# A change to a kernel

A Trainium2 kernel in raw Bass. Each change is traced through the code before it is run; then its result is given, and at the end why.

## The inputs

The reference program's inputs, by name, type and shape:

~~~text
x: float32 [1250, 1024]
src: int32 [20000]
dst: int32 [20000]
L0_gnn_ln_in_g: float32 [1024]
L0_gnn_ln_in_b: float32 [1024]
L0_gnn_W1: float32 [1024, 512]
L0_gnn_b1: float32 [512]
L0_gnn_W2: float32 [512, 256]
L0_gnn_b2: float32 [256]
L0_gnn_layer_Wa: float32 [3, 256, 256]
L0_gnn_layer_ba: float32 [3, 256]
L0_gnn_layer_Wb: float32 [3, 256, 256]
L0_gnn_layer_bb: float32 [3, 256]
L0_gnn_layer_ng: float32 [3, 256]
L0_gnn_layer_nb: float32 [3, 256]
L0_gnn_Wd1: float32 [256, 512]
L0_gnn_bd1: float32 [512]
L0_gnn_Wd2: float32 [512, 1024]
L0_gnn_bd2: float32 [1024]
L0_gnn_out_g: float32 [1024]
L0_gnn_out_b: float32 [1024]
L1_gnn_W_self0: float32 [1024, 1024]
L1_gnn_W_neigh0: float32 [1024, 1024]
L1_gnn_b0: float32 [1024]
L1_gnn_W_self1: float32 [1024, 1024]
L1_gnn_W_neigh1: float32 [1024, 1024]
L1_gnn_b1: float32 [1024]
~~~

## The kernel

This version passes the check below. Parts that the changes do not touch are left out, as marked.

~~~python
import concourse.bass as bass
from concourse import mybir
ALU = mybir.AluOpType
ACT = mybir.ActivationFunctionType
AX = mybir.AxisListType
F32 = mybir.dt.float32
F32R = mybir.dt.float32r
BF16 = mybir.dt.bfloat16
F16 = mybir.dt.float16
I32 = mybir.dt.int32
N, E = 1250, 20000
D, H, B, LAYERS = 1024, 512, 256, 3
NT = 125
T = N // NT
EC = 125
C = E // EC
PAIRS = T // 2
KD, KH, KB = D // 128, H // 128, B // 128
CH = 418
NCH = -(-N // CH)
NW = CH * NCH
EPS = 1e-5
HALVES = ((0, 0), (0, 1), (1, 0))
EXACT_COUNTS = 2 ** 12
EP = 80
DW = 50
WINDOWS = N // DW
KEYS = DW * T
GROUP = 2 * NT // DW
STATIC = 7
VISITS = STATIC + 1
VW = WINDOWS * VISITS
def raw(ap):
    return ap.bitcast(F32)
class Map:
    def __init__(self, nc, start):
        self.nc, self.at = nc, start
    def __call__(self, name, shape, dt):
# ... lines 39 to 42 left out
        self.at += -(-size // 32) * 32
        return t
def newton_rstd(dve, done, count, rstd, var_eps, root, scratch):
    dve.reciprocal(rstd, root).then_inc(done, 1)
    dve.wait_ge(done, count + 1)
    dve.tensor_tensor(scratch, rstd, rstd, ALU.mult).then_inc(done, 1)
    dve.wait_ge(done, count + 2)
    dve.tensor_tensor(scratch, scratch, var_eps, ALU.mult).then_inc(done, 1)
    dve.wait_ge(done, count + 3)
    dve.tensor_scalar(scratch, scratch, -0.5, 1.5, ALU.mult, ALU.add).then_inc(done, 1)
    dve.wait_ge(done, count + 4)
    dve.tensor_tensor(rstd, rstd, scratch, ALU.mult).then_inc(done, 1)
    dve.wait_ge(done, count + 5)
def carry_waits(eng, carried):
    eng.sem_inc(carried, 1)
def norm_stats(dve, step, count, stats, mean_var, var_eps, var_ready, halves, carried):
    for h, half in enumerate(halves):
        dve.bn_stats(stats[:, h, :], half).then_inc(step, 1)
    dve.wait_ge(step, count + len(halves))
    carry_waits(dve, carried)
    dve.bn_aggr(mean_var, stats).then_inc(step, 1)
    dve.wait_ge(step, count + len(halves) + 1)
    dve.tensor_scalar(var_eps, mean_var[:, 1:2], EPS, None, ALU.add).then_inc(var_ready, 1)
def norm_shift(dve, shift, mean_var, rstd, norm_ready):
    dve.scalar_tensor_tensor(out=shift, in0=mean_var[:, 0:1], scalar=-1.0, in1=rstd,
                             op0=ALU.mult, op1=ALU.mult).then_inc(norm_ready, 1)
def exact_counts(pe, max_degree, products):
    with pe.If(max_degree < EXACT_COUNTS):
        products(lambda ap: ap)
    with pe.Else():
        products(raw)
def graph_block(nc, block, sem, io, s):
    RING, HT, NE = 12, T // 2, NT + 1
# ... lines 76 to 93 left out
    z1_mm, z1_relu, z1_hi, z1_split = sem("z1_mm"), sem("z1_relu"), sem("z1_hi"), sem("z1_split")
    at_stored, eye_added = [sem("at_stored0"), sem("at_stored1")], sem("eye_added")
    padded, places_set = sem("padded"), sem("places_set")
    at = Map(nc, s.work_at)
# ... lines 98 to 132 left out
    weighted = at("weighted", [128, 2, C], F32)
    reach = at("reach", [128, 2], F32)
    cols = at("range_cols", [128, 2], F32)
    row = at("range_row", [128, 3 * PAIRS + WINDOWS], F32)
    trips = at("trips", [128, PAIRS], F32)
    pick = at("pick", [128, 2, VW], F32)
    assert at.at <= s.wide_at + 8 * NW * KH
    ps_counts, ps_x, ps_z1 = s.banks[0:GROUP], s.banks[5:7], [s.banks[b] for b in (7, 5, 6, 7)]
    def node_cols(p, n=2):
        return slice(2 * p * NT, 2 * p * NT + n * NT)
    def rows_slot(p, u):
        return 1 if u else 2 * (p % 2)
    def tile_halves(p):
        return [(0, 2 * p), (1, 2 * p + 1)] if p % 2 == 0 else [(1, 2 * p), (0, 2 * p + 1)]
    def window_visits(p):
        return slice(p * GROUP, (p + 1) * GROUP)
    @block.sync
    def _(sp):
        sp.dma_start(dst_i[0:EP, :, :].rearrange("p j e -> p (j e)"), io["dst_chunks"]).then_inc(dst_in, 16)
        sp.dma_start(s.ident[:, :], io["ident"]).then_inc(table_in, 16)
        sp.dma_start(table[0:EP, :], io["range_table"]).then_inc(table_in, 16)
        sp.dma_start(src_i[0:EP, :, :].rearrange("p j e -> p (j e)"), io["src_chunks"]).then_inc(src_in, 16)
        sp.dma_start(visit_ids[0:1, :, :].rearrange("p g v -> p (g v)"), io["visit_ids"]).then_inc(visit_in, 16)
        sp.dma_start(iota[:, :], io["iota"]).then_inc(visit_in, 16)
        sp.dma_start(offsets[:, :, :, :].rearrange("p q g v -> p (q g v)"), io["key_offsets"].to_broadcast([128, 2 * VW]))\
          .then_inc(visit_in, 16)
        for to, name in ((s.ln_gb[:, :, :], "ln_gb"), (s.biases[:, :], "biases")):
            sp.dma_start(to, io[name]).then_inc(consts_in, 16)
        for n in range(KD // 2 + 1):
            unit = io["W1_pairs"][n, :, :] if n < KD // 2 else io["w_units"][0, :, :]
            sp.dma_start(w_f32[n][:, :], unit).then_inc(w_in[min(n // 2, 1)], 16)
        def load_rows(p):
            for u in range(2):
                sp.wait_ge(xhat_ready, 2 * p + u - 1)
                t = 2 * p + u
                sp.dma_start(x_rows[u][:, :], io["x"][t * NT:t * NT + 128, :]).then_inc(x_in[u], 16)
        load_rows(1)
        for p in range(PAIRS):
            if p + 2 < PAIRS:
                load_rows(p + 2)
            sp.wait_ge(counts_out, 2 * GROUP * (p + 1))
            if p >= 2:
                sp.wait_ge(eye_added, 2 * (p - 1))
            for t in (2 * p, 2 * p + 1):
                sp.dma_start(io["at_dram"][t, :, :, :], raw(s.at_[:, :, t * NT:(t + 1) * NT])).then_inc(at_stored[p % 2], 16)
        s.at_landed = [(at_stored[u], 32 * ((PAIRS + 1 - u) // 2)) for u in range(2)]
    @block.scalar
    def _(act):
        def take_root(p):
            act.wait_ge(var_ready, p + 1)
            act.activation(root[0:NT, :], var_eps[0:NT, :], ACT.Sqrt).then_inc(root_ready, 1)
        def normalize(p, u):
            t = 2 * p + u
            act.wait_ge(norm_ready, p + 1)
            act.wait_ge(x_in[u], 16 * (p + 1))
            if p > 0:
                act.wait_ge(xhat_read, t - 1)
            act.activation(xhat[u][0:NT, :], x_rows[u][0:NT, :], ACT.Identity, bias=shift[0:NT, u:u + 1],
                           scale=rstd[0:NT, u:u + 1]).then_inc(xhat_ready, 1)
        def affine(p, u):
            t = 2 * p + u
            act.wait_ge(xhat_read, t + 1)
            if t > 0:
                act.wait_ge(xt_split, t)
            for k in range(KD):
                act.activation(xt_f32[:, k, :], ps_x[k // 4][:, (k % 4) * NT:(k % 4 + 1) * NT], ACT.Identity,
                               bias=s.ln_gb[:, 1, k:k + 1], scale=s.ln_gb[:, 0, k:k + 1]).then_inc(xt_affine, 1)
            act.wait_ge(xt_affine, KD * (t + 1))
            if p + u > 1:
                act.wait_ge(z1_mm, KH * (p + u - 1))
            act.activation(xt[:, rows_slot(p, u), 0, :, 0:NT], xt_f32[:, :, :], ACT.Copy).then_inc(xt_hi, 1)
        def w1_high(n):
            hi = (w1[:, 0, 2 * n:2 * n + 2, :].rearrange("p k m -> p (k m)") if n < KD // 2 else s.wring[:, 0, 0, :])
            act.wait_ge(w_in[min(n // 2, 1)], 32 + 16 * min(n // 2, 1))
            act.activation(hi, w_f32[n][:, :], ACT.Copy).then_inc(w_hi, 1)
        def read_counts(p):
            with act.Fori(0, 2) as i:
                for j in range(GROUP):
                    g = GROUP * p + j
                    act.wait_ge(hot_free, GROUP * (STATIC * (p + 1) - 1) + j + 1)
                    act.activation(raw(s.at_[:, bass.ds(i * HT, HT), g * DW:(g + 1) * DW]),
                                   ps_counts[j][:, 0:KEYS].rearrange("p (d k) -> p k d", k=T)[:, bass.ds(i * HT, HT), :],
                                   ACT.Copy).then_inc(counts_out, 1)
        def relu(p, m):
            act.wait_ge(z1_mm, KH * p + m + 1)
            if m == 0 and p > 0:
                act.wait_ge(z1_split, p)
            act.activation(z1_f32[:, m, :], ps_z1[m][:, 0:2 * NE], ACT.Relu,
                           bias=s.biases[:, m:m + 1]).then_inc(z1_relu, 1)
        for u in range(2):
            act.dma_start(x_rows[u][:, :], io["x"][u * NT:u * NT + 128, :]).then_inc(x_in[u], 16)
# ... lines 224 to 230 left out
        for p in range(PAIRS):
# ... lines 232 to 256 left out
            hi.then_inc(z1_hi, 1)
    @block.gpsimd
    def _(pool):
        def add_eye(p):
            pool.wait_ge(at_stored[p % 2], 32 * (p // 2 + 1))
            with pool.Fori(2 * p, 2 * p + 2) as t:
                block_t = raw(s.at_[0:NT, bass.ds(t, 1), bass.ds(t * NT, NT)]).rearrange("p a n -> p (a n)")
                pool.tensor_tensor(block_t, block_t, s.ident[0:NT, 0:NT], ALU.add).then_inc(eye_added, 1)
        pool.memset(hot_src[:, :, :], 1.0).then_inc(places_set, 1)
        pool.memset(more_src[:, :, :], 1.0).then_inc(places_set, 1)
        pool.memset(raw(xt[:, :, :, :, NT:NE]).rearrange("p s h k n -> p (s h k n)"), 0.0).then_inc(places_set, 1)
        pool.wait_ge(src_in, 16)
        pool.tensor_copy(src_f[0:EP, :, :], src_i[0:EP, :, :]).then_inc(edge_step, 1)
        pool.wait_ge(edge_step, 1)
        pool.tensor_scalar(part[0:EP, :, :], src_f[0:EP, :, :], 1.0 / NT, 0.5 / NT - 0.5, ALU.mult, ALU.add)\
            .then_inc(edge_step, 1)
        pool.wait_ge(edge_step, 2)
        pool.tensor_scalar(part[0:EP, :, :], part[0:EP, :, :], float(3 * 2 ** 22), None, ALU.add).then_inc(edge_step, 1)
        pool.wait_ge(edge_step, 3)
        pool.tensor_scalar(part[0:EP, :, :], part[0:EP, :, :], float(-3 * 2 ** 22), None, ALU.add).then_inc(edge_step, 1)
        pool.wait_ge(edge_step, 4)
        pool.wait_ge(dst_cast, 1)
        pool.tensor_scalar(keys[0][0:EP, :, :], dst_f[0:EP, :, :], float(T), None, ALU.mult).then_inc(edge_step, 1)
        pool.wait_ge(edge_step, 5)
        pool.tensor_tensor(keys[0][0:EP, :, :], keys[0][0:EP, :, :], part[0:EP, :, :], ALU.add).then_inc(keys_ready, 1)
        pool.tensor_scalar(part[0:EP, :, :], part[0:EP, :, :], float(-NT), None, ALU.mult).then_inc(edge_step, 1)
        pool.wait_ge(edge_step, 6)
        pool.tensor_tensor(keys[1][0:EP, :, :], src_f[0:EP, :, :], part[0:EP, :, :], ALU.add).then_inc(keys_ready, 1)
        pool.wait_ge(trips_ready, 1)
        pool.tensor_scalar(trips[0:1, 0:1], row[0:1, 0:1], 1.0, None, ALU.add).then_inc(trips_known, 1)
        for p in range(1, PAIRS):
            pool.wait_ge(trips_known, p)
            pool.tensor_tensor(trips[0:1, p:p + 1], trips[0:1, p - 1:p], row[0:1, p:p + 1], ALU.add).then_inc(trips_known, 1)
        pool.wait_ge(trips_known, PAIRS)
        pool.tensor_copy(trips_i[0:1, :], trips[0:1, :]).then_inc(trips_known, 1)
        pool.memset(raw(s.at_[:, :, N:NW]), 0.0).then_inc(padded, 1)
        for p in range(PAIRS):
            add_eye(p)
        pool.wait_ge(z1_split, 1)
        for hl in range(2):
            pool.memset(raw(s.wide[:, hl, :, N:NW]), 0.0).then_inc(padded, 1)
        pool.wait_ge(padded, 3)
    @block.vector
    def _(dve):
        def statistics(p):
# ... lines 302 to 323 left out
        def more(p, first_trip, last_trip):
            own = window_visits(p)
            with dve.Fori(first_trip, last_trip) as trip:
                dve.tensor_scalar(visits[0:EP, own], visits[0:EP, own], 1.0, None, ALU.add).then_inc(more_visit, 1)
                dve.wait_ge(more_visit, trip)
                dve.tensor_scalar(more_pick[0:EP, 0, :], visits[0:EP, own], chunk_ids[0:EP, 0:1], None, ALU.is_equal)
                dve.tensor_scalar(more_pick[0:EP, 1, :], visits[0:EP, own], chunk_ids[0:EP, 1:2], None, ALU.is_equal)\
                   .then_inc(more_picked, 1)
                dve.wait_ge(more_free, trip)
# ... lines 333 to 341 left out
                dve.wait_ge(more_picks, trip)
                dve.tensor_tensor(tab[0:EC, :, own, STATIC],
                                  ps_z1[0][0:EC, 0:2 * GROUP].rearrange("p (q g) -> p q g", q=2),
                                  offsets[0:EC, :, own, STATIC], ALU.subtract).then_inc(more_tab, 1)
        def norm_low(p, u):
            t = 2 * p + u
# ... lines 348 to 460 left out
        z1_low(PAIRS - 1)
    @block.tensor
    def _(pe):
        def turn_norm(p, u):
# ... lines 465 to 480 left out
        def choose(out, width, chosen):
            for q in range(2):
                for j in range(2):
                    mm = pe.matmul(out[0:EC, q * width:(q + 1) * width], keys[q][0:EP, j, :], chosen(j),
                                   start=(j == 0), stop=(j == 1))
            return mm
        def more(p, first_trip, last_trip):
            with pe.Fori(first_trip, last_trip) as trip:
                pe.wait_ge(more_picked, trip)
                if p > 0:
# ... lines 491 to 497 left out
        def dense(p):
            pe.wait_ge(xt_split, 2 * p + 2)
            if p == 0:
                pe.wait_ge(w_ready, KD // 2)
            own = slice(p % 2, p % 2 + 2)
            for m in range(KH):
                if m == 3:
# ... lines 505 to 507 left out
                for k in range(KD):
                    for q, (a, b) in enumerate(HALVES):
                        mm = pe.matmul(ps_z1[m][:, 0:2 * NE], w1[:, a, k, m * 128:(m + 1) * 128],
                                       xt[:, own, b, k, :], start=(k == 0 and q == 0), stop=(k == KD - 1 and q == 2))
                mm.then_inc(z1_mm, 1)
        pe.sem_inc(more_free, 1)
# ... lines 514 to 554 left out
def encoder_block(nc, block, sem, io, s):
# ... lines 556 to 590 left out
    UNITS = UNIT_B1 + LAYERS - 1
    SLOT = [0, 1, 0, 1, 0]
    FREED = [0, 0, 1, 2, 3]
    ZC = KB * NCH
    TILES = [0] + [min(T, (c + 1) * CH // NT) for c in range(NCH)]
    GROUPS = list(zip(TILES, TILES[1:]))
    ROOTS = len(GROUPS)
    assert GROUPS == [(0, 3), (3, 6), (6, 10)]
    Z0 = ZC
    ZD = Z0 + ZC * LAYERS
    def chunk(j):
        return j % KB, slice((j // KB) * CH, (j // KB + 1) * CH)
    def over_layers(eng, layer):
        with eng.Fori(0, LAYERS - 1) as i:
            layer(i, False)
        layer(LAYERS - 1, True)
    def nodes(t):
        return slice(t * NT, (t + 1) * NT)
    def h_low(eng, i, t):
        eng.wait_ge(h_hi, T * i + t + 1)
        eng.tensor_tensor(ht[:, 1, :, nodes(t)], h_f32[:, :, nodes(t)], raw(ht[:, 0, :, nodes(t)]),
                          ALU.subtract).then_inc(h_ready, 1)
    @block.sync
    def _(sp):
        for landed, count in s.at_landed:
            sp.wait_ge(landed, count)
        sp.dma_start(deg_parts[0:T, :, :], io["at_dram"][:, NT, :, :]).then_inc(deg_in, 16)
        for i in range(LAYERS):
            sp.dma_start(bb_row[:, i, :], io["bb"][i:i + 1, :].to_broadcast([128, B])).then_inc(vec_in, 16)
        for n in range(1, UNITS):
            if n >= 2:
                sp.wait_ge(w_ready, n)
            sp.dma_start(w_f32[:, :], io["w_units"][n, :, :]).then_inc(w_in, 16)
            if n == UNIT_WD1:
                for k in range(2):
                    sp.dma_start(wd_f32[k][:, :], io["Wd2"][k * 128:(k + 1) * 128, :]).then_inc(wd_in[k], 16)
        sp.wait_ge(w_ready, UNITS)
        sp.dma_start(w_f32[:, :], io["Wd2"][2 * 128:3 * 128, :]).then_inc(wd_in[2], 16)
        sp.wait_ge(wd_ready, 1)
        sp.dma_start(wd_f32[0][:, :], io["Wd2"][3 * 128:4 * 128, :]).then_inc(wd_in[0], 16)
        sp.wait_ge(z_mm, ZD)
        for row, name in ((s.bd_row, "bd2"), (s.bias_row, "out_b"), (s.gain_row, "out_g")):
            sp.dma_start(row[:, :], io[name].to_broadcast([128, D])).then_inc(s.row_in, 16)
        for u in range(2):
            sp.dma_start(s.xo[u][:, :], io["x"][u * NT:u * NT + 128, :]).then_inc(s.dx_in[u], 16)
    @block.gpsimd
    def _(pool):
        def halves(n, slot):
            pool.wait_ge(w_in, 16 * (n + 1))
            carry_waits(pool, s.carried)
            pool.tensor_copy(s.wring[:, slot, 0, :], w_f32[:, :]).then_inc(w_hi, 1)
            pool.wait_ge(w_hi, n + 1)
            pool.tensor_tensor(s.wring[:, slot, 1, :], w_f32[:, :], raw(s.wring[:, slot, 0, :]), ALU.subtract)\
                .then_inc(w_ready, 1)
        def layer(i, last):
            def add(t):
                pool.wait_ge(t_out, KB * (T * i + t + 1))
                pool.tensor_tensor(h_f32[:, :, nodes(t)], h_f32[:, :, nodes(t)], z_new[t % 2][:, :, :], ALU.add)\
                    .then_inc(h_added, 1)
            for lo in (0, 3):
                add(lo)
                add(lo + 1)
                h_low(pool, i, lo)
                add(lo + 2)
                h_low(pool, i, lo + 1)
                h_low(pool, i, lo + 2)
            for t in range(6, T):
                add(t)
            if not last:
                pool.wait_ge(w_free, FREED[UNIT_B1] + i)
                halves(UNIT_B1 + i, SLOT[UNIT_B1])
        pool.sem_inc(w_in, 16)
        pool.sem_inc(w_hi, 1)
        pool.sem_inc(w_ready, 1)
        pool.sem_inc(h_added, 2)
        for n in range(1, UNIT_B1):
            if FREED[n]:
                pool.wait_ge(w_free, FREED[n])
            halves(n, SLOT[n])
        over_layers(pool, layer)
        for k in range(KH):
            hi, lo = [s.w_self[:, h, k * D:(k + 1) * D] for h in range(2)]
            pool.wait_ge(wd_hi, k + 1)
            pool.tensor_tensor(lo, wd_f32[k % 3][:, :], raw(hi), ALU.subtract).then_inc(wd_ready, 1)
    @block.scalar
    def _(act):
        def relu(n, j, bias):
# ... lines 678 to 682 left out
        def g_high(i, t):
            act.wait_ge(g_mm, T * i + t + 1)
            act.activation(gn[0:NT, 0, t, :], ps_g[t % 4][0:NT, 0:B], ACT.Copy).then_inc(g_hi, 1)
# ... lines 686 to 704 left out
        def layer(i, last):
            def g(t):
                if not last:
                    g_high(i + 1, t)
            def chunks(lo, hi):
# ... lines 710 to 752 left out
        for j in range(KH, KH * NCH):
            if j % 2 == 0:
                wd2_high((j - KH) // 2)
            relu(ZD + j, j, BD + j % KH)
    @block.vector
    def _(dve):
        def split(n, dst_hi, dst_lo, src):
# ... lines 760 to 791 left out
        def layer(i, last):
# ... lines 793 to 796 left out
            def g(t):
                if not last:
                    g_low(i + 1, t)
            chunks(0, 3)
# ... lines 801 to 853 left out
        for j in range(KH, KH * NCH):
            split_wide(j)
    @block.tensor
    def _(pe):
        def dense(out, w, x, k_tiles):
            for k in range(k_tiles):
                for p, (a, b) in enumerate(HALVES):
                    mm = pe.matmul(out, w(a, k), x(b, k), start=(k == 0 and p == 0),
                                   stop=(k == k_tiles - 1 and p == 2))
            return mm
        def weights(slot, half):
            return lambda h, k: s.wring[:, slot, h, (half * KB + k) * B:(half * KB + k + 1) * B]
        def g_tile(t, w):
            dense(ps_g[t % 4][0:NT, 0:B], lambda h, k: ht[:, h, k, nodes(t)], w, KB).then_inc(g_mm, 1)
# ... lines 868 to 917 left out
        def layer(i, last):
# ... lines 919 to 927 left out
            turn(i, 3, 5)
            if not last:
                next_g(i, 0, 2)
            second(i, 2)
            turn(i, 5, 6)
            if last:
                last_dense(0)
                turn(i, 6, T)
                for c in range(1, NCH):
                    last_dense(c)
                return
            next_g(i, 2, 6)
            turn(i, 6, T)
            next_g(i, 6, T)
            pe.wait_ge(g_mm, T * i + 2 * T)
            pe.sem_inc(w_free, 1)
        w2 = s.wring[:, 0, :, :].rearrange("p h (k m) -> p h k m", k=KH)
        pe.wait_ge(w_ready, UNIT_W2 + 1)
        for j in range(ZC):
            m, cols = chunk(j)
            if j >= 2:
                pe.wait_ge(z_out, j - 1)
            mm = dense(ps_z[j % 2][:, 0:CH], lambda h, k: w2[:, h, k, m * 128:(m + 1) * 128],
                       lambda h, k: s.wide[:, h, k, cols], KH)
            mm.then_inc(z_mm, 1)
        pe.wait_ge(z_mm, ZC)
        pe.sem_inc(w_free, 1)
        pe.wait_ge(deg_summed, 1)
        pe.transpose(ps_t[1][0:NT, 0:T], degrees[0:T, :], s.ident[0:T, 0:T]).then_inc(deg_turned, 1)
        pe.wait_ge(w_ready, UNIT_WA + 1)
        for t in range(T):
            if t == 4:
                pe.wait_ge(degree_part, 1)
                pe.transpose(ps_t[0][0:1, 0:NT], degree_max[0:NT, :], s.ident[0:NT, 0:NT]).then_inc(degree_row, 1)
            pe.wait_ge(z_split, 2 + KB * (((t + 1) * NT - 1) // CH + 1))
            if t >= 4:
                pe.wait_ge(g_lo, t - 3)
            g_tile(t, weights(SLOT[UNIT_WA], 0))
        pe.wait_ge(g_mm, T)
        pe.sem_inc(w_free, 1)
        pe.wait_ge(degree_known, 1)
        max_degree = pe.value_load(s.max_degree[0:1, 0:1], min_val=0, max_val=E)
        over_layers(pe, layer)
def decoder_block(nc, block, sem, io, s):
    x_in, row_in = s.dx_in, s.row_in
    y_mm, y_added, xb_ready, xo_ready, z1_ready, z2_ready = (sem("y_mm"), sem("y_added"), sem("xb_ready"),
        sem("xo_ready"), sem("z1_ready"), sem("z2_ready"))
    mean_ready, sq_ready, root_ready, rstd_step, rstd_ready = [[sem(f"dec_{n}{j}") for j in range(2)]
        for n in ("mean_ready", "sq_ready", "root_ready", "rstd_step", "rstd_ready")]
    const_set, shift_ready, x2_ready = sem("const_set"), sem("shift_ready"), sem("x2_ready")
    x2_turned, ht_filled = sem("x2_turned"), sem("ht_filled")
    x2_out = [sem("x2_out0"), sem("x2_out1")]
    wn_in, wn_hi, wn_ready = [sem("wn_in0"), sem("wn_in1")], sem("wn_hi"), sem("wn_ready")
    at = Map(nc, s.dec_at)
    w_f32 = [at(f"wn_f32_{u}", [128, 512], F32) for u in range(2)]
    squares = at("squares", [128, D], BF16)
    eps = at("eps", [128, 1], F32)
    y_sum = [at(f"y_sum{u}", [128, 2], F32) for u in range(2)]
    z_sum = [at(f"z_sum{u}", [128, 1], F32) for u in range(2)]
    minus_mean, square_sum, var_eps, root, rstd, scratch = [
        [[at(f"dec_{n}{j}{u}", [128, 1], F32) for u in range(2)] for j in range(2)]
        for n in ("minus_mean", "square_sum", "var_eps", "root", "rstd", "scratch")]
    shift = [at(f"dec_shift{u}", [128, 1], F32) for u in range(2)]
    assert at.at <= s.row_at, at.at - s.row_at
    at = Map(nc, s.row_at + 5 * 4 * D)
    xo = s.xo + [at("dec_x2", [128, D], F32)]
    y, z = [[at(f"{n}{u}", [128, D], F32) for u in range(2)] for n in ("dec_y", "dec_z")]
    assert at.at <= s.ht_at, at.at - s.ht_at
    gain_row, bias_row, bd_row = s.gain_row, s.bias_row, s.bd_row
    x2, banks, ht = s.rows, s.banks, s.ht
    @block.sync
    def _(sp):
        def store(t):
            sp.wait_ge(x2_ready, t + 3)
            sp.dma_start(io["x2_dram"][t, :, :], x2[t % 2][:, :]).then_inc(x2_out[t % 2], 16)
        sp.dma_start(xo[2][:, :], io["x"][2 * NT:2 * NT + 128, :]).then_inc(x_in[2], 16)
        for t in range(3, T):
            sp.wait_ge(z2_ready, t - 2)
            sp.dma_start(xo[t % 3][:, :], io["x"][t * NT:t * NT + 128, :]).then_inc(x_in[t % 3], 16)
            store(t - 3)
        for layer in range(2):
            sp.dma_start(s.sage_bias[:, layer, :], io["sage_b"][layer:layer + 1, :].to_broadcast([128, D]))\
              .then_inc(s.bias_in, 16)
        for t in range(T - 3, T):
            store(t)
        s.x2_landed = [(x2_out[u], 16 * (T // 2 + 1)) for u in range(2)]
    @block.gpsimd
    def _(pool):
        pool.memset(eps[:, :], EPS).then_inc(const_set, 1)
        for u in range(2):
            pool.memset(x2[u][:, :], 0.0).then_inc(const_set, 1)
        for u in range(2):
            pool.dma_start(w_f32[u][:, :], io["w_neigh"][0, 0, u]).then_inc(wn_in[u], 16)
        pool.wait_ge(row_in, 48)
        for t in range(T):
            u = t % 2
            pool.wait_ge(x_in[t % 3], 16 * (t // 3) + 16)
            if t >= 2:
                pool.wait_ge(z1_ready, t - 1)
                pool.wait_ge(sq_ready[0], t - 1)
            pool.tensor_tensor(y[u][0:NT, :], xo[t % 3][0:NT, :], bd_row[0:NT, :], ALU.add).then_inc(xb_ready, 1)
            pool.wait_ge(xb_ready, t + 1)
            pool.tensor_tensor(xo[t % 3][0:NT, :], xo[t % 3][0:NT, :], bias_row[0:NT, :], ALU.add).then_inc(xo_ready, 1)
            if t < KD:
                pool.wait_ge(wn_in[u], 16 * (t // 2) + 16)
                hi, lo = [s.w_neigh[:, h, t * 512:(t + 1) * 512] for h in range(2)]
                pool.tensor_copy(hi, w_f32[u][:, :]).then_inc(wn_hi, 1)
                pool.wait_ge(wn_hi, t + 1)
                pool.tensor_tensor(lo, w_f32[u][:, :], raw(hi), ALU.subtract).then_inc(wn_ready, 1)
                if t + 2 < KD:
                    pool.wait_ge(wn_ready, t + 1)
                    pool.dma_start(w_f32[u][:, :], io["w_neigh"][0, 0, t + 2]).then_inc(wn_in[u], 16)
    @block.scalar
    def _(act):
        def deviations(t, j):
            u = t % 2
            act.wait_ge(mean_ready[j], t + 1)
            act.activation(squares[0:NT, :], (z if j else y)[u][0:NT, :], ACT.Square,
                           bias=minus_mean[j][u][0:NT, :], accum_out=square_sum[j][u][0:NT, :]).then_inc(sq_ready[j], 1)
            act.wait_ge(sq_ready[j], t + 1)
            act.activation(root[j][u][0:NT, :], square_sum[j][u][0:NT, :], ACT.Sqrt, bias=eps[0:NT, :],
                           scale=1.0 / D).then_inc(root_ready[j], 1)
        def normalize(t):
            u = t % 2
            act.wait_ge(shift_ready, t + 1)
            act.wait_ge(x2_out[u], 16 * (t // 2) + 16)
            act.wait_ge(x2_turned, t + 1)
            act.activation(x2[u][0:NT, :], z[u][0:NT, :], ACT.Identity, bias=shift[u][0:NT, :],
                           scale=rstd[1][u][0:NT, :]).then_inc(x2_ready, 1)
        def fill(t):
            act.wait_ge(x2_turned, t + 3)
            for b in range(2):
                act.activation(ht[:, 4 * b:4 * b + 4, t * NT:(t + 1) * NT],
                               banks[4 + 2 * (t % 2) + b][:, 0:4 * NT].rearrange("p (k n) -> p k n", k=4), ACT.Copy)\
                   .then_inc(ht_filled, 1)
        for u in range(2):
            act.sem_inc(x2_out[u], 16)
        act.sem_inc(x2_turned, 2)
        act.wait_ge(const_set, 3)
        for t in range(T):
            deviations(t, 0)
            if t >= 1:
                normalize(t - 1)
            deviations(t, 1)
            if t >= 1:
                fill(t - 1)
        normalize(T - 1)
        fill(T - 1)
    @block.vector
    def _(dve):
        def rstds(t, j):
            u = t % 2
            ve, rs, sc = var_eps[j][u][0:NT, :], rstd[j][u][0:NT, :], scratch[j][u][0:NT, :]
            dve.wait_ge(sq_ready[j], t + 1)
            dve.tensor_scalar(ve, square_sum[j][u][0:NT, :], 1.0 / D, EPS, ALU.mult, ALU.add).then_inc(rstd_step[j], 1)
            dve.wait_ge(root_ready[j], t + 1)
            dve.reciprocal(rs, root[j][u][0:NT, :]).then_inc(rstd_step[j], 1)
            dve.wait_ge(rstd_step[j], 4 * t + 2)
            dve.scalar_tensor_tensor(out=sc, in0=rs, scalar=ve, in1=rs, op0=ALU.mult, op1=ALU.mult)\
               .then_inc(rstd_step[j], 1)
            dve.wait_ge(rstd_step[j], 4 * t + 3)
            dve.tensor_scalar(sc, sc, -0.5, 1.5, ALU.mult, ALU.add).then_inc(rstd_step[j], 1)
            dve.wait_ge(rstd_step[j], 4 * t + 4)
            dve.tensor_tensor(rs, rs, sc, ALU.mult).then_inc(rstd_ready[j], 1)
            dve.wait_ge(rstd_ready[j], t + 1)
        def second_rstd(t):
            u = t % 2
            dve.wait_ge(x2_ready, t + 1)
            rstds(t, 1)
            dve.tensor_tensor(shift[u][0:NT, :], minus_mean[1][u][0:NT, :], rstd[1][u][0:NT, :], ALU.mult)\
               .then_inc(shift_ready, 1)
        def tile(t):
            u = t % 2
            dve.wait_ge(y_mm, t + 1)
            dve.wait_ge(xb_ready, t + 1)
            for c in range(2):
                cols = slice(512 * c, 512 * c + 512)
                dve.scalar_tensor_tensor(out=y[u][0:NT, cols], in0=banks[2 * u + c][0:NT, :], scalar=1.0,
                                         in1=y[u][0:NT, cols], op0=ALU.mult, op1=ALU.add,
                                         accum_out=y_sum[u][0:NT, c:c + 1]).then_inc(y_added, 1)
            dve.wait_ge(y_added, 2 * t + 2)
            dve.tensor_scalar(minus_mean[0][u][0:NT, :], y_sum[u][0:NT, 0:1], y_sum[u][0:NT, 1:2], -1.0 / D,
                              ALU.add, ALU.mult).then_inc(mean_ready[0], 1)
            if t >= 1:
                second_rstd(t - 1)
            dve.wait_ge(mean_ready[0], t + 1)
            dve.wait_ge(x2_ready, t + 1)
            dve.scalar_tensor_tensor(out=z[u][0:NT, :], in0=y[u][0:NT, :], scalar=minus_mean[0][u][0:NT, :],
                                     in1=gain_row[0:NT, :], op0=ALU.add, op1=ALU.mult).then_inc(z1_ready, 1)
            rstds(t, 0)
            dve.wait_ge(z1_ready, t + 1)
            dve.wait_ge(xo_ready, t + 1)
            dve.scalar_tensor_tensor(out=z[u][0:NT, :], in0=z[u][0:NT, :], scalar=rstd[0][u][0:NT, :],
                                     in1=xo[t % 3][0:NT, :], op0=ALU.mult, op1=ALU.add,
                                     accum_out=z_sum[u][0:NT, :]).then_inc(z2_ready, 1)
            dve.wait_ge(z2_ready, t + 1)
            dve.tensor_scalar(minus_mean[1][u][0:NT, :], z_sum[u][0:NT, :], -1.0 / D, None, ALU.mult)\
               .then_inc(mean_ready[1], 1)
        dve.sem_inc(x2_ready, 2)
        dve.wait_ge(row_in, 48)
        for t in range(T):
            tile(t)
        second_rstd(T - 1)
    @block.tensor
    def _(pe):
        def product(t):
            if t >= 2:
                pe.wait_ge(y_added, 2 * (t - 1))
            for c in range(2):
                for k in range(KH):
                    for p, (a, b) in enumerate(HALVES):
                        mm = pe.matmul(banks[2 * (t % 2) + c][0:NT, :], s.wide[:, a, k, t * NT:(t + 1) * NT],
                                       s.w_self[:, b, k * D + 512 * c:k * D + 512 * c + 512],
                                       start=(k == 0 and p == 0), stop=(k == KH - 1 and p == 2))
            mm.then_inc(y_mm, 1)
        def turn(t):
            pe.wait_ge(x2_ready, t + 3)
            if t >= 2:
                pe.wait_ge(ht_filled, 2 * (t - 1))
            for k in range(KD):
                mm = pe.transpose(banks[4 + 2 * (t % 2) + k // 4][:, (k % 4) * NT:(k % 4 + 1) * NT],
                                  x2[t % 2][0:NT, k * 128:(k + 1) * 128], s.ident[0:NT, 0:NT])
            mm.then_inc(x2_turned, 1)
        for t in range(T):
            product(t)
            if t >= 2:
                turn(t - 2)
        for t in range(T - 2, T):
            turn(t)
def turn_rows(pe, s, u):
    for k in range(KD):
        mm = pe.transpose(s.banks[4 + k // 4][:, (k % 4) * NT:(k % 4 + 1) * NT],
                          s.rows[u][0:NT, k * 128:(k + 1) * 128], s.ident[0:NT, 0:NT])
    mm.then_inc(s.turned, 1)
def sage_block(nc, block, sem, io, s):
    rows_in, bias_in, rows, b_rows = s.rows_in, s.bias_in, s.rows, s.sage_bias
    turned, ht_ready, st_hi, st_ready, h_used = (s.turned, sem("ht_ready"), sem("st_hi"),
# ... lines 1165 to 1188 left out
    HF = T // 2
    OUT_ROWS = ((0, 120), (120, NT))
    PHASES = [(l, hf, agg) for l in range(2) for hf in range(2) for agg in range(2)]
    def counted(phase):
        return T * phase, T * ((phase + 1) // 2), T * (phase // 2)
    @block.sync
    def _(sp):
        for landed, count in s.x2_landed:
# ... lines 1197 to 1219 left out
        for phase, (l, hf, agg) in enumerate(PHASES):
            if phase == 4:
                with sp.Fori(1, HF) as i:
                    for u in range(2):
                        sp.wait_ge(turned, 2 * i + u - 1)
                        load_rows(i, u)
            if agg:
                with sp.Fori(0, HF - 1) as i:
                    for u in range(2):
                        load_counts(phase, i, u)
# ... lines 1230 to 1232 left out
                for u in range(2):
                    load_counts(phase, HF - 1, u)
    @block.gpsimd
    def _(pool):
        for u in range(2):
            pool.memset(o[u][:, :], 0.0).then_inc(o_set, 1)
        for phase, (l, hf, agg) in enumerate(PHASES):
            if phase == 0:
                continue
            w = io["w_self" if agg else "w_neigh"]
            to = s.w_self if agg else s.w_neigh
            for u in range(2):
                pool.dma_start(w_f32[u][:, :], w[l, hf, u]).then_inc(w_in[u], 16)
            if phase >= 2:
                pool.wait_ge(h_used, T * (phase - 1) + 2)
            for k in range(KD):
                u = k % 2
                c = KD * (phase - 1) + k
                hi, lo = [to[:, h, k * 512:(k + 1) * 512] for h in range(2)]
                pool.wait_ge(w_in[u], 16 * (c // 2 + 1))
                pool.tensor_copy(hi, w_f32[u][:, :]).then_inc(w_hi, 1)
                pool.wait_ge(w_hi, c + 1)
                pool.tensor_tensor(lo, w_f32[u][:, :], raw(hi), ALU.subtract).then_inc(w_ready, 1)
                pool.wait_ge(w_ready, c + 1)
                if k + 2 < KD:
                    pool.dma_start(w_f32[u][:, :], w[l, hf, k + 2]).then_inc(w_in[u], 16)
    def through(eng, phase, stage, tile):
        if phase == 0:
            for u in range(2):
                stage(phase, 0, u)
        with eng.Fori(0, HF - 1) as i:
            for u in range(2):
                stage(phase, i + 1, u)
                tile(phase, i, u)
        for u in range(2):
            if phase + 1 < len(PHASES):
                stage(phase + 1, 0, u)
            tile(phase, HF - 1, u)
    @block.scalar
    def _(act):
        def stage(phase, i, u):
            n0, g0, o0 = counted(phase)
            t = 2 * i + u
            cols = bass.ds(t * NT, NT)
            if phase == 4:
                act.wait_ge(turned, t + 1)
                carry_waits(act, s.carried)
                for b in range(2):
                    act.activation(ht[:, 4 * b:4 * b + 4, cols],
                                   ps_t[b][:, 0:4 * NT].rearrange("p (k n) -> p k n", k=4), ACT.Copy)\
                       .then_inc(ht_ready, 1)
                act.wait_ge(ht_ready, 2 * t + 3)
            act.wait_ge(h_used, n0 + t + 1)
            carry_waits(act, s.carried)
            act.activation(st[u][:, 0, :, :], ht[:, :, cols], ACT.Copy).then_inc(st_hi, 1)
        def tile(phase, i, u):
            l, hf, agg = PHASES[phase]
            n0, g0, o0 = counted(phase)
            t = 2 * i + u
            whole = bass.ds(t, 1)
            if not agg:
                act.wait_ge(h_used, n0 + t + 3)
                carry_waits(act, s.carried)
                act.activation(g[0:NT, 0, bass.ds(t, 1), :].rearrange("p a n -> p (a n)"), ps_g[u][0:NT, :],
                               ACT.Copy).then_inc(g_hi, 1)
            elif l == 0:
                act.wait_ge(o_done, o0 + t + 3)
                act.activation(o[u][0:NT, :], o[u][0:NT, :], ACT.Relu).then_inc(o_relu, 1)
                act.wait_ge(o_relu, o0 + t + 1)
                act.dma_start(io["h1_dram"][whole, :, 512 * hf:512 * hf + 512].rearrange("a p d -> (a p) d"), o[u][:, :])\
                   .then_inc(o_out[u], 16)
            elif hf == 0:
                act.wait_ge(o_done, o0 + t + 3)
                act.dma_start(io["y_dram"][whole, :, :].rearrange("a p d -> (a p) d"), o[u][:, :]).then_inc(o_out[u], 16)
            else:
                act.wait_ge(f_var, t + 1)
                act.activation(f_rt[0:NT, :], f_ve[0:NT, :], ACT.Sqrt).then_inc(f_root, 1)
                act.wait_ge(f_norm, t + 1)
                for h, y in enumerate((res[u][0:NT, 1, :], o[u][0:NT, :])):
                    act.activation(rows[u][0:NT, 512 * h:512 * h + 512], y, ACT.Identity, bias=f_sh[u][0:NT, :],
                                   scale=f_rs[u][0:NT, :]).then_inc(f_normed, 1)
                act.wait_ge(f_normed, 2 * t + 6)
                for p0, p1 in OUT_ROWS:
                    act.dma_start(io["out"][bass.ds(t * NT + p0, p1 - p0), :], rows[u][p0:p1, :]).then_inc(o_out[u], 16)
        act.wait_ge(bias_in, 32)
        for u in range(2):
            act.sem_inc(o_out[u], 16)
        act.sem_inc(ht_ready, 1)
        act.sem_inc(f_normed, 4)
        for phase in range(len(PHASES)):
            through(act, phase, stage, tile)
        for u in range(2):
            act.wait_ge(o_out[u], 16 * (5 * HF + 1))
    @block.vector
    def _(dve):
        def stage(phase, i, u):
            n0, g0, o0 = counted(phase)
            t = 2 * i + u
            dve.wait_ge(st_hi, n0 + t + 1)
            dve.tensor_tensor(st[u][:, 1, :, :], ht[:, :, bass.ds(t * NT, NT)], raw(st[u][:, 0, :, :]),
                              ALU.subtract).then_inc(st_ready, 1)
        def tile(phase, i, u):
            l, hf, agg = PHASES[phase]
            n0, g0, o0 = counted(phase)
            t = 2 * i + u
            if not agg:
                hi, lo = [g[0:NT, h, bass.ds(t, 1), :].rearrange("p a n -> p (a n)") for h in range(2)]
                dve.wait_ge(g_hi, g0 + t + 1)
                dve.tensor_tensor(lo, ps_g[u][0:NT, :], raw(hi), ALU.subtract).then_inc(g_lo, 1)
                return
            dve.wait_ge(h_used, n0 + t + 3)
            dve.wait_ge(o_out[u], 16 * (HF * (o0 // T) + (2 if phase == 7 else 1) * i) + 16)
            dve.tensor_tensor(o[u][0:NT, :], ps_self[u][0:NT, :], b_rows[0:NT, l, 512 * hf:512 * hf + 512],
                              ALU.add).then_inc(o_biased, 1)
            dve.wait_ge(o_biased, o0 + t + 1)
            if l == 1:
                n = HF * hf + (1 + hf) * i + (1 + hf)
                dve.wait_ge(res_in[u], 16 * n)
                dve.tensor_tensor(o[u][0:NT, :], o[u][0:NT, :], res[u][0:NT, 0, :], ALU.add).then_inc(o_resid, 1)
                dve.wait_ge(o_resid, T * hf + t + 1)
            dve.wait_ge(o_mm, o0 + t + 3)
            dve.scalar_tensor_tensor(out=o[u][0:NT, :], in0=ps_a[u][0:NT, :], scalar=s.deg_inv[0:NT, bass.ds(t, 1)],
                                     in1=o[u][0:NT, :], op0=ALU.mult, op1=ALU.add).then_inc(o_done, 1)
            if l == 1 and hf == 1:
                dve.wait_ge(o_done, o0 + t + 3)
                norm_stats(dve, f_step, 8 * t, f_st[0:NT, :, :], f_mv[0:NT, :], f_ve[0:NT, :], f_var,
                           [res[u][0:NT, 1, :], o[u][0:NT, :]], s.carried)
                dve.wait_ge(f_var, t + 1)
                dve.wait_ge(f_root, t + 1)
                newton_rstd(dve, f_step, 8 * t + 3, f_rs[u][0:NT, :], f_ve[0:NT, :], f_rt[0:NT, :], f_sc[0:NT, :])
                norm_shift(dve, f_sh[u][0:NT, :], f_mv[0:NT, :], f_rs[u][0:NT, :], f_norm)
        dve.sem_inc(g_lo, 2)
        dve.sem_inc(o_done, 2)
        dve.wait_ge(bias_in, 32)
        dve.wait_ge(o_set, 2)
        for phase in range(len(PHASES)):
            through(dve, phase, stage, tile)
    @block.tensor
    def _(pe):
        def turn(i, u):
            t = 2 * i + u
            pe.wait_ge(rows_in[u], 16 * i + 16)
            pe.wait_ge(ht_ready, 2 * t + 1)
            turn_rows(pe, s, u)
        def product(out, u, w):
            for k in range(KD):
                for p, (a, b) in enumerate(HALVES):
                    mm = pe.matmul(out, st[u][:, a, k, :], w[:, b, k * 512:(k + 1) * 512],
                                   start=(k == 0 and p == 0), stop=(k == KD - 1 and p == 2))
            return mm
        def tile(phase, i, u):
            l, hf, agg = PHASES[phase]
            n0, g0, o0 = counted(phase)
            t = 2 * i + u
            pe.wait_ge(st_ready, n0 + t + 1)
            if not agg:
                pe.wait_ge(g_lo, g0 + t + 1)
                product(ps_g[u][0:NT, :], u, s.w_neigh).then_inc(h_used, 1)
                return
            pe.wait_ge(o_done, o0 + t + 1)
            product(ps_self[u][0:NT, :], u, s.w_self).then_inc(h_used, 1)
            pe.wait_ge(g_lo, g0 + 2)
            pe.wait_ge(a_in[u], 16 * (HF * (o0 // T) + i) + 16)
            def products(cast):
                for k in range(T):
                    for h in range(2):
                        mm = pe.matmul(ps_a[u][0:NT, :], cast(a_st[u][0:NT, k, :]), cast(g[0:NT, h, k, :]),
                                       start=(k == 0 and h == 0), stop=(k == T - 1 and h == 1))
                mm.then_inc(o_mm, 1)
            exact_counts(pe, max_degree, products)
        def products(phase):
            first_of_layer, last_of_layer = phase == 4, phase == 3
            with pe.Fori(0, HF - 1) as i:
                for u in range(2):
                    tile(phase, i, u)
                    if first_of_layer:
                        turn(i + 1, u)
            for u in range(2):
                tile(phase, HF - 1, u)
                if last_of_layer:
                    turn(0, u)
        pe.sem_inc(h_used, 2)
        pe.sem_inc(o_mm, 2)
        max_degree = pe.value_load(s.max_degree[0:1, 0:1], min_val=0, max_val=E)
        for phase in range(len(PHASES)):
            if phase > 0:
                pe.wait_ge(w_ready, KD * phase)
            products(phase)
class Places:
    pass
def places(nc):
    s = Places()
    at = Map(nc, -(-nc.sbuf_base // 32) * 32)
    s.ident = at("ident", [128, 128], F32)
    s.deg_inv = at("deg_inv", [128, T], F32)
    s.deg = at("deg", [128, T], F32)
    s.max_degree = at("max_degree", [128, 1], I32)
    s.ln_gb = at("ln_gb", [128, 2, KD], F32)
    s.biases = at("biases", [128, 4 + 2 + 3 * 2 * LAYERS + 4], F32)
    s.wide_at = at.at
    s.wide = at("wide", [128, 2, KH, NW], F32R)
    s.at_at = at.at
    s.at_ = at("a_turned", [128, T, NW], F32R)
    s.work_at = at.at
    at.at += 2 * KD * NW * 4
    s.ring_at = at.at
    s.wring = at("weight_slots", [128, 2, 2, 1024], F32R)
    s.stage_at = at.at
    s.g_at = s.wide_at
    at = Map(nc, s.g_at + 2 * T * 512 * 4)
    s.w_self = at("w_self", [128, 2, KD * 512], F32R)
    s.w_neigh = at("w_neigh", [128, 2, KD * 512], F32R)
    s.rows = [at(f"h_rows{u}", [128, D], F32) for u in range(2)]
    s.sage_bias = at("sage_bias", [128, 2, D], F32)
    s.dec_at = at.at
    s.row_at = s.work_at + 4 * KB * NW * 4
    at = Map(nc, s.row_at)
    s.gain_row, s.bias_row, s.bd_row = [at(n, [128, D], F32) for n in ("gain_row", "bias_row", "bd_row")]
    s.xo = [at(f"dec_x{u}", [128, D], F32) for u in range(2)]
    s.ht_at = at.at + 5 * 4 * D
    s.ht = nc.alloc_sbuf_tensor_at("h_turned", [128, KD, N], F32, offset=s.ht_at)
    assert s.ht_at + 4 * KD * N <= nc.sbuf_usable_end
    s.dx_in = [nc.alloc_semaphore(f"dx_in{u}") for u in range(3)]
    s.row_in = nc.alloc_semaphore("row_in")
    s.rows_in = [nc.alloc_semaphore(f"rows_in{u}") for u in range(2)]
    s.bias_in = nc.alloc_semaphore("bias_in")
    s.turned = nc.alloc_semaphore("turned")
    s.carried = nc.alloc_semaphore("carried")
    s.banks = [nc.alloc_psum_tensor(f"bank{b}", [128, 512], F32) for b in range(8)]
    return s
def layout(inputs):
    import numpy as np
    a = {name: np.asarray(v) for name, v in inputs.items()}
    g = {name[len("L0_gnn_"):]: v for name, v in a.items() if name.startswith("L0_gnn_")}
    def cols(v):
        return v.reshape(-1, 128).T
    def pair(first, second):
        return np.stack([first, second]).reshape(2, KB, 128, B).transpose(2, 0, 1, 3).reshape(1, 128, 1024)
    chunk = np.arange(C).reshape(EP, 2)
    table = np.zeros((EP, 4 + 2 * C), np.float32)
    table[:, 0:2] = chunk
    table[0:WINDOWS, 2] = DW * np.arange(WINDOWS)
    table[0:WINDOWS, 3] = DW * np.arange(WINDOWS) + DW
    table[:, 4:4 + C] = chunk.T.reshape(1, C) + 1
    table[:, 4 + C:4 + 2 * C] = C - chunk.T.reshape(1, C)
    empty = np.zeros((B, B), np.float32)
    out = {
        "x": np.concatenate([a["x"], np.zeros((128 - NT, D), np.float32)]),
        "src_chunks": a["src"].reshape(EP, 2 * EC),
        "dst_chunks": a["dst"].reshape(EP, 2 * EC),
        "range_table": table,
        "visit_ids": np.tile(np.arange(VISITS), WINDOWS).astype(np.float32)[None],
        "key_offsets": np.concatenate([np.repeat(KEYS * np.arange(WINDOWS), VISITS), np.zeros(VW)]).astype(np.float32)[None],
        "iota": np.broadcast_to(np.arange(KEYS).astype(np.float16), (128, KEYS)),
        "ident": np.eye(128, dtype=np.float32),
        "biases": np.concatenate([cols(g["b1"]), cols(g["b2"])] + [cols(g[n]) for n in
                                 ("layer_ba", "layer_ng", "layer_nb")] + [cols(g["bd1"])], 1),
        "bb": g["layer_bb"],
        "W1_pairs": g["W1"].reshape(KD // 2, 2, 128, H).transpose(0, 2, 1, 3).reshape(KD // 2, 128, 2 * H),
        "w_units": np.concatenate([
            g["W2"].reshape(KH, 128, B).transpose(1, 0, 2).reshape(1, 128, 1024),
            pair(g["layer_Wa"][0], empty), pair(g["layer_Wb"][0], g["layer_Wa"][1]),
            g["Wd1"].reshape(KB, 128, H).transpose(1, 0, 2).reshape(1, 128, 1024)]
            + [pair(g["layer_Wb"][i], g["layer_Wa"][i + 1] if i + 1 < LAYERS else empty) for i in range(1, LAYERS)]),
        "Wd2": g["Wd2"],
        "bd2": g["bd2"][None], "out_g": g["out_g"][None], "out_b": g["out_b"][None],
        "w_self": np.stack([a["L1_gnn_W_self0"], a["L1_gnn_W_self1"]]).reshape(2, KD, 128, 2, 512).transpose(0, 3, 1, 2, 4),
        "w_neigh": np.stack([a["L1_gnn_W_neigh0"], a["L1_gnn_W_neigh1"]]).reshape(2, KD, 128, 2, 512).transpose(0, 3, 1, 2, 4),
        "sage_b": np.stack([a["L1_gnn_b0"], a["L1_gnn_b1"]]),
        "ln_gb": np.stack([cols(g["ln_in_g"]), cols(g["ln_in_b"])], 1),
    }
    return {name: np.ascontiguousarray(v) for name, v in out.items()}
def program(nc, io):
    s = places(nc)
    for stage in (graph_block, encoder_block, decoder_block, sage_block):
        with nc.Block() as block:
            stage(nc, block, nc.alloc_semaphore, io, s)
def kernel(**inputs):
    import concourse.bacc as bacc
    import numpy as np
    from concourse.bass_utils import run_bass_kernel_spmd
    nc = bacc.Bacc("TRN2", target_bir_lowering=False, num_devices=1)
    arrays = layout(inputs)
    io = {name: nc.dram_tensor(name, a.shape, mybir.dt.from_np(a.dtype), kind="ExternalInput").ap()
          for name, a in arrays.items()}
    for name, shape in (("at_dram", (T, 128, T, NT)), ("x2_dram", (T, 128, D)), ("h1_dram", (T, 128, D)),
                        ("y_dram", (T, 128, 512))):
        io[name] = nc.dram_tensor(name, shape, F32, kind="Internal").ap()
    io["out"] = nc.dram_tensor("out", (N, D), F32, kind="ExternalOutput").ap()
    program(nc, io)
    r = run_bass_kernel_spmd(nc, [arrays], core_ids=[0])
    return np.asarray(r.results[0]["out"])
~~~

## The check

Each version is built for the chip and then run in the instruction-level simulator with its race detector on. The run must end, and the outputs must be finite and agree with the reference within bounds. A version can fail by a data race, a semaphore race, a deadlock, NaN or inf, wrong values, a read of memory that it has not written, or a refusal by the build. The simulator fills memory that was never written with NaN and refuses most reads of bytes that still belong to an earlier tile.

## Change 1, to the kernel above

~~~diff
--- before.py
+++ after.py
@@ -970,8 +970,8 @@
         over_layers(pe, layer)
 def decoder_block(nc, block, sem, io, s):
     x_in, row_in = s.dx_in, s.row_in
-    y_mm, y_added, xb_ready, xo_ready, z1_ready, z2_ready = (sem("y_mm"), sem("y_added"), sem("xb_ready"),
-        sem("xo_ready"), sem("z1_ready"), sem("z2_ready"))
+    y_mm, y_added, z1_ready, z2_ready = sem("y_mm"), sem("y_added"), sem("z1_ready"), sem("z2_ready")
+    y_in, xb_ready, xo_ready = [[sem(f"{n}{u}") for u in range(2)] for n in ("dec_y_in", "xb_ready", "xo_ready")]
     mean_ready, sq_ready, root_ready, rstd_step, rstd_ready = [[sem(f"dec_{n}{j}") for j in range(2)]
         for n in ("mean_ready", "sq_ready", "root_ready", "rstd_step", "rstd_ready")]
     const_set, shift_ready, x2_ready = sem("const_set"), sem("shift_ready"), sem("x2_ready")
@@ -1000,8 +1000,18 @@
         def store(t):
             sp.wait_ge(x2_ready, t + 3)
             sp.dma_start(io["x2_dram"][t, :, :], x2[t % 2][:, :]).then_inc(x2_out[t % 2], 16)
+        def start_y(t):
+            sp.dma_start(y[t % 2][:, :], io["x"][t * NT:t * NT + 128, :]).then_inc(y_in[t % 2], 16)
+        for t in range(2):
+            start_y(t)
         sp.dma_start(xo[2][:, :], io["x"][2 * NT:2 * NT + 128, :]).then_inc(x_in[2], 16)
+        sp.wait_ge(z1_ready, 1)
+        sp.wait_ge(sq_ready[0], 1)
+        start_y(2)
         for t in range(3, T):
+            sp.wait_ge(z1_ready, t - 1)
+            sp.wait_ge(sq_ready[0], t - 1)
+            start_y(t)
             sp.wait_ge(z2_ready, t - 2)
             sp.dma_start(xo[t % 3][:, :], io["x"][t * NT:t * NT + 128, :]).then_inc(x_in[t % 3], 16)
             store(t - 3)
@@ -1018,16 +1028,13 @@
             pool.memset(x2[u][:, :], 0.0).then_inc(const_set, 1)
         for u in range(2):
             pool.dma_start(w_f32[u][:, :], io["w_neigh"][0, 0, u]).then_inc(wn_in[u], 16)
-        pool.wait_ge(row_in, 48)
         for t in range(T):
             u = t % 2
             pool.wait_ge(x_in[t % 3], 16 * (t // 3) + 16)
-            if t >= 2:
-                pool.wait_ge(z1_ready, t - 1)
-                pool.wait_ge(sq_ready[0], t - 1)
-            pool.tensor_tensor(y[u][0:NT, :], xo[t % 3][0:NT, :], bd_row[0:NT, :], ALU.add).then_inc(xb_ready, 1)
-            pool.wait_ge(xb_ready, t + 1)
-            pool.tensor_tensor(xo[t % 3][0:NT, :], xo[t % 3][0:NT, :], bias_row[0:NT, :], ALU.add).then_inc(xo_ready, 1)
+            pool.wait_ge(y_in[u], 16 * (t // 2) + 16)
+            pool.dma_start(y[u][0:NT, :], io["bd2"].to_broadcast([NT, D]), accum_op=ALU.add).then_inc(xb_ready[u], 16)
+            pool.dma_start(xo[t % 3][0:NT, :], io["out_b"].to_broadcast([NT, D]), accum_op=ALU.add)\
+                .then_inc(xo_ready[u], 16)
             if t < KD:
                 pool.wait_ge(wn_in[u], 16 * (t // 2) + 16)
                 hi, lo = [s.w_neigh[:, h, t * 512:(t + 1) * 512] for h in range(2)]
@@ -1099,7 +1106,7 @@
         def tile(t):
             u = t % 2
             dve.wait_ge(y_mm, t + 1)
-            dve.wait_ge(xb_ready, t + 1)
+            dve.wait_ge(xb_ready[u], 16 * (t // 2) + 16)
             for c in range(2):
                 cols = slice(512 * c, 512 * c + 512)
                 dve.scalar_tensor_tensor(out=y[u][0:NT, cols], in0=banks[2 * u + c][0:NT, :], scalar=1.0,
@@ -1116,7 +1123,7 @@
                                      in1=gain_row[0:NT, :], op0=ALU.add, op1=ALU.mult).then_inc(z1_ready, 1)
             rstds(t, 0)
             dve.wait_ge(z1_ready, t + 1)
-            dve.wait_ge(xo_ready, t + 1)
+            dve.wait_ge(xo_ready[u], 16 * (t // 2) + 16)
             dve.scalar_tensor_tensor(out=z[u][0:NT, :], in0=z[u][0:NT, :], scalar=rstd[0][u][0:NT, :],
                                      in1=xo[t % 3][0:NT, :], op0=ALU.mult, op1=ALU.add,
                                      accum_out=z_sum[u][0:NT, :]).then_inc(z2_ready, 1)
@@ -1505,8 +1512,14 @@
 def program(nc, io):
     s = places(nc)
     for stage in (graph_block, encoder_block, decoder_block, sage_block):
+        own = []
+        def sem(name):
+            own.append(nc.alloc_semaphore(name))
+            return own[-1]
         with nc.Block() as block:
-            stage(nc, block, nc.alloc_semaphore, io, s)
+            stage(nc, block, sem, io, s)
+        if stage is graph_block:
+            nc.clear_and_free_semaphores(own)
 def kernel(**inputs):
     import concourse.bacc as bacc
     import numpy as np
~~~

### Trace

1. The diff, in order.
   - Decoder semaphores: scalar `xb_ready` and `xo_ready` become pairs indexed by u, and a pair `y_in` is new.
   - Sync: `start_y(t)` loads x into `y[t % 2]`, 128 rows. It runs at once for t=0,1 and behind `z1_ready` and `sq_ready[0]` for t>=2.
   - GpSimd: `row_in` wait, WAR waits and two `tensor_tensor` adds go. Two accumulating DMAs come in, bd2 into y and out_b into xo.
   - Vector: waits become `xb_ready[u]` and `xo_ready[u]` at 16 * (t // 2) + 16.
   - `program`: each stage's semaphores are collected in `own`. After `graph_block`, `nc.clear_and_free_semaphores(own)` runs.

2. Legality of the new DMAs. Both are issued from GpSimd, and the Trainium skill's page "DMA: Bandwidth & Descriptors" gives per-element accumulate to SWDGE only. Destinations `y[u][0:NT, :]` and `xo[t % 3][0:NT, :]` are fp32 SBUF, and each element is named once. The broadcast is in the source, which may repeat. Sources are `io["bd2"]` and `io["out_b"]`, shape [1, D], same dtype. Legal. SBUF does not grow.

3. First writes of y. Does `start_y(0)` land in memory that is still used? y sits between `s.row_at + 5*4*D` and `s.ht_at`; the encoder's late loads go to the three rows and `s.xo[0:2]`, below that. The DMA is issued in the decoder's block. The load also reads x up to row 1250 + 3 at t=9 (1125 to 1253), and x was padded by 3 rows. This closes.

4. Reuse of y. `start_y(2)` waits `z1_ready` 1 and `sq_ready[0]` 1, so both readers of y[0], z1 on Vector and the Square on Scalar, are done. At t=5: `z1_ready` 4 and `sq_ready[0]` 4 mean tile 3, the last user of y[1]. At t=9: 8 and 8, tile 7. Each holds.

5. The accumulate into y. GpSimd waits `y_in[u]` at 16 * (t // 2) + 16. For t=2 that is 32 on `y_in[0]`. Could load 2's increments meet the wait for 16? Load 2 is behind `z1_ready` 1, which is behind Vector's wait on `xb_ready[0]` 16, which needs the accumulate that was issued after the wait for 16. Ordered. The same chain protects `xb_ready[u]`: accumulate t+2 follows z1 of tile t, which follows the wait for accumulate t. Closed.

6. Removal of `row_in`: GpSimd no longer reads `bd_row` or `bias_row`; Vector keeps `dve.wait_ge(row_in, 48)` for `gain_row`. Closed.

7. Cycles in the decoder. At t=3 sync waits `z1_ready` 2, then `z2_ready` 1, then stores 0 behind `x2_ready` 3. Tile 1's z1 needs `x2_ready` 2, given by the initial `sem_inc`. At t=5, z1 of tile 3 needs `x2_ready` 4, which is normalize(1), free through the initial `x2_out[1]` 16. Normalize(2) needs store 0, issued at t=3. No cycle.

8. `xo_ready[u]`, tile 0. Vector does z1(0), increments `z1_ready`, runs `rstds(0, 0)`, then waits `xo_ready[0]` at 16. Does anything hold the tile 2 accumulate on that semaphore until then? It needs `x_in[2]` 16, loaded at the start of the decoder, and `y_in[0]` 32. `start_y(2)` needs `z1_ready` 1 and `sq_ready[0]` 1, both reached before Vector's wait on `xo_ready[0]`. GpSimd itself never waits on `xo_ready`.

9. So accumulates 0 and 2 into xo may both be in flight with increments on `xo_ready[0]`. Their being on one queue does not help: the same DMA page says two DMAs are not ordered in completion, and warns that with a shared semaphore a later DMA's engine increments can fill an earlier count. Middle trip, t=4 and 6: xo(6) needs `z2_ready` 4 (tile 3) and `start_y(6)` needs `z1_ready` 5 (tile 4's z1). Tile 4's `xo_ready[0]` wait for 48 comes after z1(4), so the same overlap. Last pair, 7 and 9, likewise. This is a wait that different increments can meet.

10. Now the semaphores that `program` clears. `graph_block` makes `at_stored` by `sem("at_stored0"), sem("at_stored1")`, so both are in `own`. It then sets `s.at_landed = [(at_stored[u], 32 * ((PAIRS + 1 - u) // 2)) ...]`: with PAIRS = 5 the counts are 96 and 64. The encoder's first sync instructions are `for landed, count in s.at_landed: sp.wait_ge(landed, count)`.

11. Are the stores complete before the clear? `add_eye(4)` waits 96 on `at_stored[0]` and `add_eye(3)` waits 64 on `at_stored[1]`, so no late increment arrives. But the encoder's wait is traced after the clear and wants the old totals.

12. What can happen at that wait? The printed lines put no wait or barrier between the clear and the encoder's block; what the builder adds there is not shown. If the clear runs on one engine while sync goes on, the wait for 96 and the clear are unordered, and a clear not ordered with a wait is a semaphore race. If the clear is fenced, sync meets 0 and stands for ever, unless a freed number is given to an encoder semaphore, in which case foreign increments can meet the wait. The first of these is a semaphore race, the second a hang.

13. `s.x2_landed` is built from decoder semaphores, which are not cleared. The `s.*` semaphores come from `nc.alloc_semaphore` in `places` and are not in `own`. Closed.

14. Weighing. Data placement and reuse of y hold. Two faults are found here. The earliest is the encoder's wait on a semaphore already cleared and freed, seen as a race with the clear, or as a hang if fenced and not reused. The second is `xo_ready[u]`, shared by tiles t and t+2 with no order between accumulate t landing and accumulate t+2 being issued. Both point to a semaphore race as the likelier report, with deadlock as the main rival.

Verdict before the run: it fails with a semaphore race (chance of passing: 4 in 100).

### Result

The version failed with a semaphore race.

~~~text
SemaphoreRace: SP (I-2944) waits for semaphore $160 at_stored0 >= 96 but is not ordered after Pool (I-2917) (cleared it to 0), which can make it false again: on hardware the wait may pass before that, after it, or never.
~~~

## Trying a fix

Steps 10 to 12 found it: SP (I-2944) is the encoder's `sp.wait_ge(landed, count)` for `at_stored0` ($160) at 96, and Pool (I-2917) is the clear to 0. Retain both `at_stored` semaphores and fence the clear before freed numbers are reused. Step 9's `xo_ready[u]` overlap needs separate semaphores too.

~~~diff
--- before.py
+++ after.py
@@ -93,5 +93,5 @@
         sem("xt_hi"), sem("xt_split"))
     z1_mm, z1_relu, z1_hi, z1_split = sem("z1_mm"), sem("z1_relu"), sem("z1_hi"), sem("z1_split")
-    at_stored, eye_added = [sem("at_stored0"), sem("at_stored1")], sem("eye_added")
+    at_stored, eye_added = [nc.alloc_semaphore(f"at_stored{u}") for u in range(2)], sem("eye_added")
     padded, places_set = sem("padded"), sem("places_set")
     at = Map(nc, s.work_at)
@@ -972,5 +972,6 @@
     x_in, row_in = s.dx_in, s.row_in
     y_mm, y_added, z1_ready, z2_ready = sem("y_mm"), sem("y_added"), sem("z1_ready"), sem("z2_ready")
-    y_in, xb_ready, xo_ready = [[sem(f"{n}{u}") for u in range(2)] for n in ("dec_y_in", "xb_ready", "xo_ready")]
+    y_in, xb_ready = [[sem(f"{n}{u}") for u in range(2)] for n in ("dec_y_in", "xb_ready")]
+    xo_ready = [sem(f"xo_ready{u}") for u in range(3)]
     mean_ready, sq_ready, root_ready, rstd_step, rstd_ready = [[sem(f"dec_{n}{j}") for j in range(2)]
         for n in ("mean_ready", "sq_ready", "root_ready", "rstd_step", "rstd_ready")]
@@ -1035,5 +1036,5 @@
             pool.dma_start(y[u][0:NT, :], io["bd2"].to_broadcast([NT, D]), accum_op=ALU.add).then_inc(xb_ready[u], 16)
             pool.dma_start(xo[t % 3][0:NT, :], io["out_b"].to_broadcast([NT, D]), accum_op=ALU.add)\
-                .then_inc(xo_ready[u], 16)
+                .then_inc(xo_ready[t % 3], 16)
             if t < KD:
                 pool.wait_ge(wn_in[u], 16 * (t // 2) + 16)
@@ -1124,5 +1125,5 @@
             rstds(t, 0)
             dve.wait_ge(z1_ready, t + 1)
-            dve.wait_ge(xo_ready[u], 16 * (t // 2) + 16)
+            dve.wait_ge(xo_ready[t % 3], 16 * (t // 3) + 16)
             dve.scalar_tensor_tensor(out=z[u][0:NT, :], in0=z[u][0:NT, :], scalar=rstd[0][u][0:NT, :],
                                      in1=xo[t % 3][0:NT, :], op0=ALU.mult, op1=ALU.add,
@@ -1521,4 +1522,5 @@
         if stage is graph_block:
             nc.clear_and_free_semaphores(own)
+            nc.all_engine_barrier()
 def kernel(**inputs):
     import concourse.bacc as bacc
~~~

The encoder finds 96 and 64 on uncleared semaphores, and the barrier puts the clear before every reuse. Accumulate t+3 on `xo_ready[t % 3]` follows `x_in`, hence `z2_ready` of tile t and its wait. Three more semaphores stay in use than before the repair, against the many that `graph_block` frees. The risks are the barrier call itself, a graph semaphore carried over in a left-out line, and a fault in the accumulating DMAs that the first message hid. Chance of passing: 80 in 100.

The patched version passed the check.

The run confirms the three parts together, not each alone, and not on a chip. The patch cures the reported fault: the clear stays, and both `at_stored` counts survive it. Given up are two freed numbers, one semaphore for `xo_ready[t % 3]`, and any overlap across the new barrier. Whether the barrier or the `xo_ready` hunk was needed to pass was not tested. That `graph_block` frees many rests partly on left-out lines.

## Why change 1 failed

The rule comes from the message: a wait must be ordered with a clear that can falsify it. `add_eye` has already seen both totals, so no later store raises them again: a wait that looks before the clear passes, and one that looks after it does not.

In the passing kernel the wait stood unchanged, and nothing cleared the semaphores.

A chip could be harmed: the message says that on hardware the wait may pass before the clear, after it, or never.

The trace in hindsight. The forecast was right. Steps 10 to 12 decided it. Step 12 left open how the builder emits the clear; the message settles it as Pool clearing while SP is unordered. The second fault, steps 8 and 9, was not reported in this run. The patched version removes it with three `xo_ready` semaphores: accumulate t+3 follows the load into `xo[t % 3]`, which follows tile t's z2 and so Vector's wait. How that fault would be reported alone was not run. No deciding step rested on left-out lines.

To carry over. When a change clears or frees a stage's semaphores, list every one that later code still waits on, such as through a shared object. Check that each such wait is ordered before the clear, or that it is ordered after the clear and its count is reached again. Order alone is not enough: a wait placed after the clear that still wants the old total hangs.
